# A change to a kernel

A Trainium2 kernel in raw Bass. Each change is traced through the code before it is run; then its result is given, and at the end why.

## The inputs

From the reference program:

~~~python
kernel_name = 'mk_flamingo_gated_d2_seqx_r4_f7d096'
~~~

The reference program's inputs, by name, type and shape:

~~~text
x: float32 [1, 2048, 256]
ctx_2048: float32 [1, 1601, 512]
mask_BxS2_if0: int32 [1, 1601]
mask_BxS2_ik0: int32 [1, 1601]
g_xattn: float32 [2]
g_ffn: float32 [2]
L0_xattn_W_in: float32 [256, 256]
L0_xattn_b_in: float32 [256]
L0_xattn_g_res: float32 [256]
L0_xattn_g_init: float32 [512]
L0_ffn_router_w: float32 [256, 8]
L0_ffn_router_b: float32 [8]
L0_ffn_w1: float32 [8, 256, 2048]
L0_ffn_w2: float32 [8, 1024, 256]
L1_xattn_b: float32 [1]
L1_ffn_rw1: float32 [256, 1024]
L1_ffn_rb1: float32 [1024]
L1_ffn_rw2: float32 [1024, 8]
L1_ffn_rb2: float32 [8]
L1_ffn_w1: float32 [8, 256, 1024]
L1_ffn_b1: float32 [8, 1024]
L1_ffn_w2: float32 [8, 1024, 256]
L1_ffn_b2: float32 [8, 256]
~~~

## The kernel

This version passes the check below. Parts that the changes do not touch are left out, as marked.

~~~python
from contextlib import ExitStack
import numpy as np
import concourse.bass as bass
from concourse import mybir
F32 = mybir.dt.float32
F32R = mybir.dt.float32r
I32 = mybir.dt.int32
U32 = mybir.dt.uint32
BF16 = mybir.dt.bfloat16
ALU = mybir.AluOpType
ACT = mybir.ActivationFunctionType
AX = mybir.AxisListType
P = 128
D = 256
T = 2048
NC = T // P
S2 = 1601
NK = 13
REM = S2 - 12 * P
E = 8
FF = 1024
NT0 = T // P + E - 1
NT1 = 2 * T // P + E - 1
EPS = 1e-5
MASKED = -1e30
BEYOND = -3e38
# ... lines 27 to 29 left out
C_N = 1346
SMN = 2960
# ... lines 32 to 55 left out
    def __init__(self, sem):
        self.sem, self.n = sem, 0
    def step(self, e, made):
        self.n += 1
        made.then_inc(self.sem, 1)
        e.wait_ge(self.sem, self.n)
def build(nc, cst, x, ctx_2048, plen, kmask, g_xattn, g_ffn, W_in, b_in, g_res, g_init, rw0, rb0, w01, w02,
          att_b, rw1, rb1, rw2, rb2, w11, w12, b12, out):
    es = ExitStack()
    with es:
        def sb(name, shape, dt=F32):
            return es.enter_context(nc.sbuf_tensor(name, shape, dt))[:, :]
        def sem(name):
            return es.enter_context(nc.semaphore(name))
        X = sb("X", [P, NC * D]).rearrange("p (c d) -> p c d", d=D)
        WS = [sb(f"WS{i}", [P, 6144]) for i in range(2)]
        KS = sb("KS", [P, E * NK * P], F32R).rearrange("p (h k) -> p h k", h=E)
        V = sb("V", [P, NK * D]).rearrange("p (c d) -> p c d", d=D)
        Z0 = sb("Z0", [P, 4096])
        Z1 = sb("Z1", [P, 4096])
        QS = [sb(f"QS{i}", [P, 2048], F32R).rearrange("p (h q) -> p h q", h=4) for i in range(2)]
        AK = [sb(f"AK{i}", [P, 1024], F32R).rearrange("p (h c) -> p h c", h=8) for i in range(2)]
        AU = [sb(f"AU{i}", [P, 512], F32R).rearrange("p (h c) -> p h c", h=4) for i in range(2)]
        MBH = sb("MBH", [P, 2 * NK], F32R)
        CT = sb("CT", [P, C_N])
        SM = sb("SM", [P, SMN])
        SI = sb("SI", [P, 128], I32)
        CK = Z1[:, 0:NK * D].rearrange("p (c d) -> p c d", d=D)
        PQ = es.enter_context(nc.psum_tensor("PQ", [P, 2048], F32))[:, :]
        PB = [PQ[:, 512 * i:512 * i + 512] for i in range(4)]
        PB += [es.enter_context(nc.psum_tensor(f"PB{i}", [P, 512], F32))[:, :] for i in range(4, 8)]
        def scratch(name, rows):
            return nc.dram_tensor(name, [rows, D], F32, kind="Internal").ap()
        dep_d, xs0, ys0, xs1, ys1 = (scratch(n, r) for n, r in (
            ("dep_d", NK * P), ("xs0", NT0 * P), ("ys0", NT0 * P), ("xs1", NT1 * P), ("ys1", NT1 * P)))
        at = [0]
        def sm(n):
            at[0] += n
            assert at[0] <= SMN, at[0]
            return SM[:, at[0] - n:at[0]]
        ident, ones = CT[:, C_ID:C_ID + P], CT[:, C_ONE:C_ONE + P]
        gates, tg, attb, gres = sm(4), sm(4), sm(1), sm(2)
        rw0s, rb0s, rb1s, rw2s, rb2s = sm(16), sm(8), sm(8), sm(64), sm(8)
        ssk, ssv, rs, mb = sm(NK), sm(NK), sm(NK), sm(NK)
        st6, mv, rst, rst2, nh = sm(NC * 6), sm(NC * 2), sm(NC), sm(NC), sm(16)
# ... lines 101 to 103 left out
        m1, m2, pr, tt, pos = sm(NC), sm(NC), sm(2 * NC), sm(NC), sm(2 * NC)
        cnt, nti, bi, bas = sm(E), sm(E), sm(E), sm(E)
        mxx, sc7 = sm(80), sm(280)
        plugi, posi, eidi, ntii, mski = SI[:, 0:16], SI[:, 16:48], SI[:, 48:88], SI[:, 88:96], SI[:, 96:109]
# ... lines 108 to 111 left out
        LOH = Z0[:, 2304:2304 + NK * P].rearrange("p (j q) -> p j q", q=P)
# ... lines 113 to 116 left out
        DR = [Z0[:, 1792 + 256 * i:2048 + 256 * i] for i in range(2)]
        zero = WS[1][:, 3072:5120]
        HIN = [WS[1][:, 256 * i:256 * i + 256] for i in range(4)]
        HT = [WS[1][:, 1024 + 256 * i:1280 + 256 * i] for i in range(4)]
        DG = [WS[1][:, 2048 + 256 * i:2304 + 256 * i] for i in range(4)]
        XN, XT = HIN, HT
        FXL = [Z0[:, 256 * i:256 * i + 256] for i in range(2)]
        FXT = [Z0[:, 512 + 256 * i:768 + 256 * i] for i in range(2)]
        FS = [Z0[:, 1024 + 512 * i:1536 + 512 * i] for i in range(4)]
        FY = [Z0[:, 3072 + 256 * i:3328 + 256 * i] for i in range(2)]
        FB = [Z0[:, 3584 + 256 * i:3840 + 256 * i] for i in range(2)]
        GR = [Z1[:, 256 * i:256 * i + 256] for i in range(8)]
        RW1 = Z0[:, 0:2048].rearrange("p (k n) -> p k n", k=2)
        QT = [Z0[:, 2048 + 128 * i:2176 + 128 * i] for i in range(2)]
        REC, OT = Z0[:, 2304:2816], Z0[:, 2816:3328]
        MP = [Z0[:, 3328 + 16 * i:3344 + 16 * i] for i in range(2)]
        MX = Z0[:, 3360:3364]
        PT = [Z1[:, 512 * i:512 * i + 512] for i in range(8)]
        PT += [WS[0][:, 2048 + 512 * i:2560 + 512 * i] for i in range(8)]
        ACC = [WS[i][:, 0:2048] for i in range(2)]
        PIECE = 402
        XR = [Z1[:, 256 * i:256 * i + 256] for i in range(4)]
        XG = [Z1[:, 1024 + 1024 * i:2048 + 1024 * i].rearrange("p (k q) -> p k q", k=2) for i in range(2)]
        HR = [Z1[:, 3072 + 512 * i:3584 + 512 * i] for i in range(2)]
        LT = Z0[0:8, 2048:2560]
# ... lines 142 to 147 left out
        d_sc = [[sem(f"d_sc{l}{i}") for i in range(4)] for l in range(2)]
        d_up = [[sem(f"d_up{l}{i}") for i in range(2)] for l in range(2)]
        d_down = [[sem(f"d_down{l}{i}") for i in range(2)] for l in range(2)]
        d_bias = [sem(f"d_bias{i}") for i in range(2)]
        d_xl = [[sem(f"d_xl{l}{i}") for i in range(2)] for l in range(2)]
        d_y = [[sem(f"d_y{l}{i}") for i in range(2)] for l in range(2)]
        d_gr = [[sem(f"d_gr{l}{i}") for i in range(8)] for l in range(2)]
        d_rw1, d_out = sem("d_rw1"), sem("d_out")
        v_pad, p_set, a_tg = sem("v_pad"), sem("p_set"), sem("a_tg")
        v_len, t_plg, v_loh, v_hst, v_cn, v_plug = (sem(n) for n in ("v_len", "t_plg", "v_loh", "v_hst", "v_cn", "v_plug"))
        a_ss, v_pw, p_pw = sem("a_ss"), sem("v_pw"), sem("p_pw")
        v_u, t_dep, v_dep, v_win = sem("v_u"), sem("t_dep"), sem("v_dep"), sem("v_win")
        v_hin, t_hin, a_ht, t_h, v_x1 = sem("v_hin"), sem("t_hin"), sem("a_ht"), sem("t_h"), sem("v_x1")
# ... lines 161 to 163 left out
        v_flag, t_flag, v_mbh, v_ka, t_ka = (sem(n) for n in ("v_flag", "t_flag", "v_mbh", "v_ka", "t_ka"))
        t_tr, a_tr, t_up, t_down, v_y = (
            [sem(f"{n}{l}") for l in range(2)] for n in ("t_tr", "a_tr", "t_up", "t_down", "v_y"))
        a_silu, v_h, a_h = sem("a_silu"), sem("v_h"), sem("a_h")
        v_x2, v_qn, p_q, t_q, a_q, t_pc, v_pc, v_m, t_m, a_m = (
            sem(n) for n in ("v_x2", "v_qn", "p_q", "t_q", "a_q", "t_pc", "v_pc", "v_m", "t_m", "a_m"))
        t_s, a_p, p_acc, t_v, v_rec, a_ot, v_ot, t_ot, v_x3 = (
            sem(n) for n in ("t_s", "a_p", "p_acc", "t_v", "v_rec", "a_ot", "v_ot", "t_ot", "v_x3"))
        t_xr, v_xr, v_xg, t_hr, a_hr, t_lm, v_lt, t_lt = (
            sem(n) for n in ("t_xr", "v_xr", "v_xg", "t_hr", "a_hr", "t_lm", "v_lt", "t_lt"))
        v_x4 = sem("v_x4")
        vc = Chain(sem("v_own"))
        pc = Chain(sem("p_own"))
        bank_of = {}
        def landed(i, slots):
            return 16 * (i // slots + 1)
        def val_done(n, kc, hh):
            before = 80 * n + 4 * kc + 4 * max(0, (kc - 1) // 2)
            return before + hh + (5 if kc and kc % 2 == 0 else 1)
        def acc_done(n, kc, hh):
            return 24 * n + 4 * (max(kc, 1) // 2) + hh + 1
        def on_pool(kc):
            return kc == 0 or kc % 2 == 1
        def interleaved(maxima, scores, values, attended, turned_out, into_x):
            side = iter(())
            for step in range(8 * NK + 1):
                n, kc = divmod(step, NK)
                if kc == 0:
                    side = maxima(n + 1) if n < 7 else iter(())
                    next(side, None)
                left = (5, 5, 6)[kc % 3] if kc < NK - 1 else 0
                if n < 8:
                    for hh in range(4):
                        scores(n, kc, hh)
                        if kc:
                            next(side, None)
                        if kc == 3 and hh == 1 and n:
                            into_x(n - 1)
                    for _ in range(left - (4 if kc else 0)):
                        next(side, None)
                if step:
                    m, j = divmod(step - 1, NK)
                    values(m, j)
                    if j == NK - 1:
                        attended(m)
                if kc == 2 and n and n < 8:
                    turned_out(n - 1)
            turned_out(7)
            into_x(7)
        block = es.enter_context(nc.Block())
        @block.tensor
        def _(e):
            def turned(ring, key, ins, done):
                b = ring["banks"][ring["n"] % len(ring["banks"])]
                ring["n"] += 1
                bank_of[key] = b
                if ring["free"].get(b):
                    e.wait_ge(*ring["free"][b])
                ring["free"][b] = done
                for i, v in enumerate(ins):
                    t = e.transpose(PB[b][:, i * P:i * P + P], v, ident)
                return t
# ... lines 226 to 246 left out
            for c in range(NC + 2):
                if c < NC:
# ... lines 249 to 254 left out
                    e.transpose(PB[4 + c % 2][:, 0:P], HIN[c % 4][:, 0:P], ident)
                    e.transpose(PB[4 + c % 2][:, P:2 * P], HIN[c % 4][:, P:2 * P], ident).then_inc(t_hin, 1)
                b = c - 1
                if 0 <= b < NC:
# ... lines 259 to 282 left out
            def ranks(l):
                n = E * NC * (1 + l)
                e.wait_ge(v_oh[l], 1)
                e.matmul(PB[4][:, 0:n], CT[:, C_U:C_U + P], OH[:, 0:n], start=True, stop=True)
                e.matmul(PB[5][:, 0:n], ones, OH[:, 0:n], start=True, stop=True).then_inc(t_rank[l], 1)
# ... lines 288 to 292 left out
            def experts(l, nt, ring, extra):
                up_n = 2 * FF if l == 0 else FF
                def turn_x(i):
                    e.wait_ge(d_xl[l][i % 2], landed(i, 2))
                    turned(ring, ("x", l, i), [FXL[i % 2][:, k * P:k * P + P] for k in range(2)],
                           (a_tr[l], ring["n"] + 1)).then_inc(t_tr[l], 1)
                    bank_of["xt", l, i] = ring["n"]
                def up(c):
                    i, n = divmod(c, 2)
                    w = WS[i % 2][:, 0:2 * up_n].rearrange("p (k n) -> p k n", k=2)
                    if n == 0:
                        e.wait_ge(a_tr[l], bank_of["xt", l, i])
                        e.wait_ge(d_up[l][i % 2], landed(i, 2))
                    if l == 0 and c >= 2:
                        e.wait_ge(v_h, c - 1)
                    if l == 1 and c >= 4:
                        e.wait_ge(a_h, c - 3)
                    for part in range(2 - l):
                        bank = PB[2 * (c % 2) + part] if l == 0 else PB[c % 4]
                        for j in range(4):
                            o = part * FF + (4 * n + j) * P
                            for k in range(2):
                                t = e.matmul(bank[:, j * P:j * P + P], w[:, k, o:o + P], FXT[i % 2][:, k * P:k * P + P],
                                             start=k == 0, stop=k == 1)
                        t.then_inc(t_up[l], 1)
                def down(c):
                    i, n = divmod(c, 2)
                    w = WS[i % 2][:, 4096:6144].rearrange("p (c n) -> p c n", c=8)
                    y = PB[6 + i % 2][:, 0:D]
                    e.wait_ge((v_h, a_h)[l], c + 1)
                    if n == 0:
                        e.wait_ge(d_down[l][i % 2], landed(i, 2))
                        if i >= 2:
                            e.wait_ge(v_y[l], i - 1)
                    for j in range(4):
                        t = e.matmul(y, FS[c % 4][:, j * P:j * P + P], w[:, 4 * n + j, :],
                                     start=n == 0 and j == 0, stop=n == 1 and j == 3)
                    t.then_inc(t_down[l], 1)
                turn_x(0)
                for c in range(2 * nt + 1):
                    if c < 2 * nt:
                        up(c)
                    if c % 2 == 0 and c // 2 + 1 < nt:
                        turn_x(c // 2 + 1)
                    if c >= 1:
                        down(c - 1)
                    extra(c)
            ring0 = {"banks": (4, 5), "n": 0, "free": {4: (v_flag, 3), 5: (v_flag, 3)}}
            def keys(c):
                if c % 2 == 0 and 1 <= c // 2 <= NK:
                    k = c // 2 - 1
                    e.wait_ge(v_ka, k + 1)
                    for f in range(2):
                        t = turned(ring0, ("k", k, f), [AK[k % 2][:, 4 * f + h, :].bitcast(F32) for h in range(4)],
                                   (a_tr[0], ring0["n"] + 1))
                        t.then_inc(t_tr[0], 1)
                        bank_of["kt", k, f] = ring0["n"]
            experts(0, NT0, ring0, keys)
            ring = {"banks": (4, 5, 3), "n": 0, "free": dict(ring0["free"])}
            def maxima(n):
                hf = n % 2
                q = QS[n % 2]
                def turn_q(t4):
                    j = 4 * n + t4
                    e.wait_ge(p_q, j + 1)
                    turned(ring, ("q", j), [AK[j % 2][:, h, :].bitcast(F32) for h in range(4)],
                           (a_q, j + 1)).then_inc(t_q, 1)
                def turn_m(t4):
                    j = 4 * n + t4
                    e.wait_ge(v_m, j + 1)
                    turned(ring, ("m", j), [AU[j % 2][:, h, :].bitcast(F32) for h in range(4)],
                           (a_m, j + 1)).then_inc(t_m, 1)
                turn_q(0)
                yield
                for t4 in range(4):
                    e.wait_ge(a_q, 4 * n + t4 + 1)
                    for i in range(16):
                        h, s = divmod(i, 4)
                        r = 16 * (4 * n + t4) + i
                        b = ring["banks"][ring["n"] % 3]
                        ring["n"] += 1
                        bank_of["pc", r] = b
                        if ring["free"].get(b):
                            e.wait_ge(*ring["free"][b])
                        ring["free"][b] = (v_pc, r + 1)
                        e.matmul(PB[b][:, 0:PIECE], q[:, h, t4 * P:t4 * P + P],
                                 KS[:, 4 * hf + h, s * PIECE:(s + 1) * PIECE], start=True,
                                 stop=True).then_inc(t_pc, 1)
                        if i == 6 and t4 < 3:
                            turn_q(t4 + 1)
                        if i == 8 and t4:
                            turn_m(t4 - 1)
                        yield
                turn_m(3)
            def scores(n, kc, hh):
                g = 52 * n + 4 * kc + hh
                if kc == 0 and hh == 0:
                    e.wait_ge(a_m, 4 * n + 4)
                if g >= 3:
                    e.wait_ge(a_p, g - 2)
                e.matmul(PB[g % 3], KS[:, 4 * (n % 2) + hh, kc * P:kc * P + P], QS[n % 2][:, hh, :],
                         start=True, stop=True).then_inc(t_s, 1)
            def summed(n, kc, start, stop, src):
                for hh in range(4):
                    e.matmul(PB[7][32 * hh:32 * hh + 32, :], ones[:, 0:32], src(hh), start=start, stop=stop,
                             tile_position=(0, 32 * hh)).then_inc(t_v, 1)
            def values(n, kc):
                hf = n % 2
                g = 52 * n + 4 * kc
                e.wait_ge(a_p, g + 4)
                if kc == 0 and n:
                    e.wait_ge(a_ot, n)
                for hh in range(4):
                    e.matmul(PB[6][32 * hh:32 * hh + 32, :], V[:, kc, (4 * hf + hh) * 32:(4 * hf + hh) * 32 + 32],
                             PT[(g + hh) % 16], start=kc == 0, stop=kc == NK - 1,
                             tile_position=(0, 32 * hh)).then_inc(t_v, 1)
                if not on_pool(kc):
                    if kc == 2 and n:
                        e.wait_ge(v_rec, n)
                    summed(n, kc, kc == 2, False, lambda hh: PT[(g + hh) % 16])
                if kc == NK - 1:
                    e.wait_ge(p_acc, acc_done(n, NK - 2, 3))
                    summed(n, kc, False, True, lambda hh: ACC[n % 2][:, 512 * hh:512 * hh + 512])
            def turned_out(n):
                e.wait_ge(v_ot, n + 1)
                turned(ring, ("o", n), [OT[:, j * P:j * P + P] for j in range(4)], (v_x3, n + 1)).then_inc(t_ot, 1)
            for _ in maxima(0):
                pass
            interleaved(maxima, scores, values, lambda n: None, turned_out, lambda n: None)
            def lm(g, f):
                m = 8 * g + f
                e.wait_ge(a_hr, m + 1)
                if f == 0 and g:
                    e.wait_ge(v_lt, g)
                e.matmul(PB[6][0:8, :], rw2s[:, 8 * f:8 * f + 8], HR[m % 2], start=f == 0, stop=f == 7).then_inc(t_lm, 1)
            for g in range(4):
# ... lines 429 to 433 left out
                for f in range(9):
                    if f < 8:
                        m = 8 * g + f
                        if f == 0:
                            e.wait_ge(v_xg, 4 * g + 4)
                        if m == 0:
                            e.wait_ge(d_rw1, 16)
                            e.wait_ge(a_p, 416)
                            e.wait_ge(v_rec, 8)
                            e.wait_ge(a_ot, 8)
                        if m >= 3:
                            e.wait_ge(a_hr, m - 2)
                        for k in range(2):
                            t = e.matmul(PB[m % 3], RW1[:, k, f * P:f * P + P], XG[g % 2][:, k, :], start=k == 0,
                                         stop=k == 1)
# ... lines 449 to 461 left out
        def _(e):
            def stats(c):
                vc.step(e, e.bn_stats(st6[:, 6 * c:6 * c + 6], X[:, c, :]))
                e.bn_aggr(mv[:, 2 * c:2 * c + 2], st6[:, 6 * c:6 * c + 6]).then_inc(vc.sem, 1)
                vc.n += 1
            def inv_std(a=0, b=NC):
                e.wait_ge(vc.sem, vc.n)
                e.tensor_scalar(rst[:, a:b], var[:, a:b], EPS, None, ALU.add).then_inc(v_pw, 1)
            e.memset(CK[:, 12, :], 0.0).then_inc(v_pad, 1)
            e.memset(V[:, 12, :], 0.0).then_inc(v_pad, 1)
# ... lines 472 to 512 left out
            def evac_dep(c):
                e.wait_ge(t_dep, c + 1)
                if c >= 2:
                    e.wait_ge(d_dep[c % 2], landed(c - 2, 2))
                e.tensor_tensor(DR[c % 2], PB[6 + c % 2][:, 0:D], bIB, ALU.add).then_inc(v_dep, 1)
# ... lines 518 to 561 left out
                def pick(k, m, done=None):
                    vc.step(e, e.tensor_reduce(m, l3, AX.X, ALU.max))
                    vc.step(e, e.tensor_tensor(a3, l3, m.unsqueeze(2).broadcast_to([P, NC, E]), ALU.is_lt))
                    vc.step(e, e.scalar_tensor_tensor(a3, a3, 100.0, iota, ALU.mult, ALU.add))
                    vc.step(e, e.tensor_reduce(tt, a3, AX.X, ALU.min))
                    vc.step(e, e.tensor_tensor(oh[:, k * NC:(k + 1) * NC, :], iota,
                                               tt.unsqueeze(2).broadcast_to([P, NC, E]), ALU.is_equal))
# ... lines 569 to 633 left out
            def experts(l, nt, extra):
                def gated(c):
                    h = FS[c % 4]
                    e.wait_ge(t_up[l], 2 * c + 2)
                    e.wait_ge(a_silu, c + 1)
                    e.tensor_tensor(h, h, PB[2 * (c % 2) + 1], ALU.mult).then_inc(v_h, 1)
                def out_row(i):
                    y = PB[6 + i % 2][:, 0:D]
                    e.wait_ge(t_down[l], 2 * i + 2)
                    if i >= 2:
                        e.wait_ge(d_y[l][i % 2], landed(i - 2, 2))
                    if l == 0:
                        e.tensor_copy(FY[i % 2], y).then_inc(v_y[l], 1)
                    else:
                        e.wait_ge(d_bias[i % 2], landed(i, 2))
                        e.tensor_tensor(FY[i % 2], y, FB[i % 2], ALU.add).then_inc(v_y[l], 1)
                for c in range(2 * nt + 1):
                    if c < 2 * nt and l == 0:
                        gated(c)
                    if c >= 2 and c % 2 == 0:
                        out_row((c - 2) // 2)
                    extra(c)
            def keys(c):
                if c % 2 == 1 and c // 2 < NK:
# ... lines 658 to 662 left out
                    if k >= 2:
                        e.wait_ge(t_tr[0], bank_of["kt", k - 2, 1])
                    e.tensor_copy(a[:, :, 0:32], k3).then_inc(vc.sem, 1)
                    vc.n += 1
                    e.tensor_copy(a[:, :, 32:64], k3)
                    for j, o in ((0, 96), (1, 98)):
                        e.tensor_copy(a[:, :, o:o + 1], MBH[:, j * NK + k:j * NK + k + 1].bitcast(F32)
                                      .unsqueeze(1).broadcast_to([P, E, 1]))
                    e.wait_ge(vc.sem, vc.n)
                    e.tensor_tensor(a[:, :, 64:96], k3, a[:, :, 0:32].bitcast(F32), ALU.subtract).then_inc(v_ka, 1)
            experts(0, NT0, keys)
            def added(g):
                for c in range(4 * g, 4 * g + 4):
                    e.wait_ge(d_gr[0][c % 8], landed(c, 8))
                    e.scalar_tensor_tensor(X[:, c, :], GR[c % 8], pr[:, c:c + 1], X[:, c, :], ALU.mult,
                                           ALU.add).then_inc(v_x2, 1)
                    e.wait_ge(v_x2, c + 1)
                    stats(c)
            def query_norms(a, b):
                e.tensor_scalar(rst2[:, a:b], rst[:, a:b], flag[:, 2:3], None, ALU.mult).then_inc(v_qn, 1)
            def split(j):
                au = AU[j % 2]
                mp = MP[j % 2].rearrange("p (h s) -> p h s", s=4)
                e.wait_ge(v_pc, 16 * j + 16)
                if j >= 2:
                    e.wait_ge(t_m, j - 1)
                e.tensor_reduce(MX, mp, AX.X, ALU.max)
                vc.step(e, e.tensor_reduce(au[:, :, 97:98], mp, AX.X, ALU.max))
                e.tensor_tensor(au[:, :, 99:100], MX.unsqueeze(2), au[:, :, 97:98].bitcast(F32),
                                ALU.subtract).then_inc(v_m, 1)
            def maxima(n):
                yield
                for t4 in range(4):
                    j = 4 * n + t4
                    for i in range(16):
                        r = 16 * j + i
                        e.wait_ge(t_pc, r + 1)
                        if i == 0 and j >= 2:
                            e.wait_ge(v_m, j - 1)
                        e.tensor_reduce(MP[j % 2][:, i:i + 1], PB[bank_of["pc", r]][:, 0:PIECE], AX.X,
                                        ALU.max).then_inc(v_pc, 1)
                        if i == 15:
                            split(j)
                        yield
            def attended(n):
                e.wait_ge(t_v, 80 * n + 80)
                e.reciprocal(REC, PB[7]).then_inc(v_rec, 1)
                e.wait_ge(v_rec, n + 1)
                e.wait_ge(a_ot, n + 1)
                e.tensor_tensor(OT, OT, REC, ALU.mult).then_inc(v_ot, 1)
            def into_x(n):
                qg, hf = divmod(n, 2)
                e.wait_ge(t_ot, n + 1)
                v = X[:, 4 * qg:4 * qg + 4, hf * P:hf * P + P]
                e.scalar_tensor_tensor(v, PB[bank_of["o", n]].rearrange("p (c d) -> p c d", c=4), tg[:, 1:2], v, ALU.mult,
                                       ALU.add).then_inc(v_x3, 1)
                if hf:
                    e.wait_ge(v_x3, n + 1)
                    for c in range(4 * qg, 4 * qg + 4):
                        stats(c)
            added(0)
            inv_std(0, 4)
            e.wait_ge(p_pw, 5)
            query_norms(0, 4)
            for i, _ in enumerate(maxima(0)):
                if i in (8, 20, 32):
                    added((i + 4) // 12)
            inv_std(4, NC)
            e.wait_ge(p_pw, 6)
            query_norms(4, NC)
            interleaved(maxima, lambda *a: None, lambda *a: None, attended, lambda n: None, into_x)
            inv_std()
            e.wait_ge(p_pw, 7)
            e.wait_ge(t_v, 640)
            for g in range(4):
                for t4 in range(4):
                    c = 4 * g + t4
# ... lines 740 to 746 left out
                    e.tensor_copy(XG[g % 2][:, :, t4 * P:t4 * P + P],
                                  PB[bank_of["xr", c]][:, 0:D].rearrange("p (k q) -> p k q", k=2)).then_inc(v_xg, 1)
                e.wait_ge(t_lm, 8 * g + 8)
                if g:
# ... lines 751 to 755 left out
            for c in range(NC):
                if c >= 4:
                    e.wait_ge(d_sc[1][c % 4], 2 * landed(c - 4, 4))
                e.tensor_scalar(XR[c % 4], X[:, c, :], mean[:, c:c + 1], rst[:, c:c + 1], ALU.subtract,
                                ALU.mult).then_inc(v_xs[1], 1)
            experts(1, NT1, lambda c: None)
            for c in range(NC):
                for k in range(2):
                    s = (2 * c + k) % 8
                    e.wait_ge(d_gr[1][s], landed(c, 4))
                    e.scalar_tensor_tensor(X[:, c, :], GR[s], pr[:, k * NC + c:k * NC + c + 1], X[:, c, :], ALU.mult,
                                           ALU.add).then_inc(v_x4, 1)
                    e.wait_ge(v_x4, 2 * c + k + 1)
        @block.scalar
        def _(e):
# ... lines 771 to 802 left out
            def experts(l, nt, extra):
                def turn_x(i):
                    e.wait_ge(t_tr[l], bank_of["xt", l, i])
                    if i >= 2:
                        e.wait_ge(t_up[l], (2 - l) * 2 * (i - 1))
                    e.activation(FXT[i % 2], PB[bank_of["x", l, i]][:, 0:D], ACT.Copy).then_inc(a_tr[l], 1)
                def gated(c):
                    i, n = divmod(c, 2)
                    e.wait_ge(t_up[l], 2 * c + 1 if l == 0 else c + 1)
                    if c >= 4:
                        e.wait_ge(t_down[l], c - 3)
                    if l == 0:
                        e.activation(FS[c % 4], PB[2 * (c % 2)], ACT.Silu).then_inc(a_silu, 1)
                    else:
                        for j in range(4):
                            o = 2 * FF + 4 * n + j
                            t = e.activation(FS[c % 4][:, j * P:j * P + P], PB[c % 4][:, j * P:j * P + P], ACT.Silu,
                                             bias=WS[i % 2][:, o:o + 1])
                        t.then_inc(a_h, 1)
                turn_x(0)
                for c in range(2 * nt + 1):
                    if c < 2 * nt:
                        gated(c)
                    if c % 2 == 0 and c // 2 + 1 < nt:
                        turn_x(c // 2 + 1)
                    extra(c)
            def keys(c):
                if c % 2 == 0 and 1 <= c // 2 <= NK:
                    k = c // 2 - 1
                    for f in range(2):
                        e.wait_ge(t_tr[0], bank_of["kt", k, f])
                        e.activation(KS[:, 4 * f:4 * f + 4, k * P:k * P + P],
                                     PB[bank_of["k", k, f]].rearrange("p (h k) -> p h k", h=4),
                                     ACT.Copy).then_inc(a_tr[0], 1)
            experts(0, NT0, keys)
            def maxima(n):
                q = QS[n % 2]
                def turn_q(t4):
                    j = 4 * n + t4
                    e.wait_ge(t_q, j + 1)
                    if n >= 2 and t4 == 0:
                        e.wait_ge(t_s, 52 * (n - 1))
                    e.activation(q[:, :, t4 * P:t4 * P + P], PB[bank_of["q", j]].rearrange("p (h k) -> p h k", h=4),
                                 ACT.Copy).then_inc(a_q, 1)
                def turn_m(t4):
                    j = 4 * n + t4
                    e.wait_ge(t_m, j + 1)
                    e.activation(q[96:128, :, t4 * P:t4 * P + P],
                                 PB[bank_of["m", j]][96:128, :].rearrange("p (h k) -> p h k", h=4),
                                 ACT.Copy).then_inc(a_m, 1)
                turn_q(0)
                yield
                for t4 in range(4):
                    for i in range(16):
                        if i == 6 and t4 < 3:
                            turn_q(t4 + 1)
                        if i == 8 and t4:
                            turn_m(t4 - 1)
                        yield
                turn_m(3)
            def scores(n, kc, hh):
                g = 52 * n + 4 * kc + hh
                e.wait_ge(t_s, g + 1)
                if g >= 16:
                    m, rest = divmod(g - 16, 52)
                    k, h = divmod(rest, 4)
                    e.wait_ge(t_v, val_done(m, k, h))
                    if on_pool(k):
                        e.wait_ge(p_acc, acc_done(m, k, h))
                else:
                    e.wait_ge(v_x2, NC)
                e.activation(PT[g % 16], PB[g % 3], ACT.Exp).then_inc(a_p, 1)
            def attended(n):
                e.wait_ge(t_v, 80 * n + 80)
                if n:
                    e.wait_ge(t_ot, n)
                e.activation(OT, PB[6], ACT.Copy).then_inc(a_ot, 1)
            for _ in maxima(0):
                pass
            interleaved(maxima, scores, lambda *a: None, attended, lambda n: None, lambda n: None)
            for m in range(32):
                f = m % 8
                e.wait_ge(t_hr, m + 1)
                if m >= 2:
# ... lines 887 to 892 left out
        def _(e):
# ... lines 894 to 903 left out
            for t in AK:
                e.memset(t[:, :, 97:98].bitcast(F32), -1.0).then_inc(p_set, 1)
                e.memset(t[:, :, 99:100].bitcast(F32), -1.0).then_inc(p_set, 1)
            def power(v, n):
                e.wait_ge(v_pw, n)
                e.tensor_tensor(v, v, nh[:, 0:v.shape[1]], ALU.pow).then_inc(p_pw, 1)
            power(rs, 1)
            power(rst, 2)
            power(rst2, 3)
            e.wait_ge(v_plug, 1)
            e.wait_ge(d_dep[0], landed(NK - 1, 2))
            e.wait_ge(d_dep[1], landed(NK - 2, 2))
            for c in range(NC):
                if c >= 4:
                    e.wait_ge(v_x1, c - 3)
                e.indirect_dma_start(DG[c % 4], None, dep_d, bass.IndirectOffsetOnAxis(
                    ap=plugi[:, c:c + 1].bitcast(U32), axis=0)).then_inc(d_dg[c % 4], 16)
            power(rst, 4)
            e.wait_ge(v_pos[0], 1)
            e.wait_ge(d_clear[0], 48)
            for c in range(NC):
                e.wait_ge(v_xs[0], c + 1)
                e.indirect_dma_start(xs0, bass.IndirectOffsetOnAxis(ap=posi[:, c:c + 1].bitcast(U32), axis=0),
                                     XN[c % 4], None).then_inc(d_sc[0][c % 4], 16)
            def fetched(g):
                for c in range(4 * g, 4 * g + 4):
                    if c >= 8:
                        e.wait_ge(v_x2, c - 7)
                    e.indirect_dma_start(GR[c % 8], None, ys0, bass.IndirectOffsetOnAxis(
                        ap=posi[:, c:c + 1].bitcast(U32), axis=0)).then_inc(d_gr[0][c % 8], 16)
            e.wait_ge(d_y[0][0], landed(NT0 - 1, 2))
            e.wait_ge(d_y[0][1], landed(NT0 - 2, 2))
            e.wait_ge(v_y[0], NT0)
            def queries(j):
                n, t4 = divmod(j, 4)
                qg, hf = divmod(n, 2)
                c = 4 * qg + t4
                a, qt = AK[j % 2], QT[j % 2]
                q3 = qt.rearrange("p (h d) -> p h d", h=4)
                e.wait_ge(v_qn, 2 if qg else 1)
                if j < 2:
                    e.wait_ge(t_tr[0], bank_of["kt", NK - 1, 1])
                    for o, v in ((96, 1.0), (97, 0.0), (98, 1.0), (99, 0.0)):
                        e.memset(a[:, 0:4, o:o + 1].bitcast(F32), v)
                else:
                    e.wait_ge(t_q, j - 1)
                pc.step(e, e.tensor_scalar(qt, X[:, c, hf * P:hf * P + P], mean[:, c:c + 1], rst2[:, c:c + 1],
                                           ALU.subtract, ALU.mult))
                e.tensor_copy(a[:, 0:4, 64:96], q3)
                pc.step(e, e.tensor_copy(a[:, 0:4, 0:32], q3))
                e.tensor_tensor(a[:, 0:4, 32:64], q3, a[:, 0:4, 0:32].bitcast(F32), ALU.subtract).then_inc(p_q, 1)
            fetched(0)
            fetched(1)
            power(rst[:, 0:4], 5)
            queries(0)
            queries(1)
            fetched(2)
            fetched(3)
            queries(2)
            queries(3)
            power(rst[:, 4:NC], 6)
            queries(4)
            queries(5)
            def maxima(n):
                yield
                for t4 in range(4):
                    for i in range(16):
                        if i == 2 and t4 == 0:
                            queries(4 * n + 2)
                        if i == 6 and t4 < 3 and 4 * n + t4 + 3 < 32:
                            queries(4 * n + t4 + 3)
                        yield
            def scores(n, kc, hh):
                if not on_pool(kc) or kc == 0:
                    return
                g = 52 * n + 4 * kc + hh
                acc = ACC[n % 2][:, 512 * hh:512 * hh + 512]
                e.wait_ge(a_p, g + 1)
                if kc == 1:
                    if n >= 2:
                        e.wait_ge(t_v, 80 * (n - 1))
                    e.tensor_tensor(acc, PT[(g - 4) % 16], PT[g % 16], ALU.add).then_inc(p_acc, 1)
                else:
                    e.wait_ge(p_acc, acc_done(n, kc - 2, hh))
                    e.tensor_tensor(acc, acc, PT[g % 16], ALU.add).then_inc(p_acc, 1)
            interleaved(maxima, scores, lambda *a: None, lambda n: None, lambda n: None, lambda n: None)
            power(rst, 7)
            e.wait_ge(v_pos[1], 1)
            e.wait_ge(d_clear[1], 80)
            for c in range(NC):
                e.wait_ge(v_xs[1], c + 1)
                for k in range(2):
                    j = k * NC + c
                    e.indirect_dma_start(xs1, bass.IndirectOffsetOnAxis(ap=posi[:, j:j + 1].bitcast(U32), axis=0),
                                         XR[c % 4], None).then_inc(d_sc[1][c % 4], 16)
            e.wait_ge(d_y[1][0], landed(NT1 - 1, 2))
            e.wait_ge(d_y[1][1], landed(NT1 - 2, 2))
            for c in range(NC):
                if c >= 4:
                    e.wait_ge(v_x4, 2 * (c - 4) + 2)
                for k in range(2):
                    s = (2 * c + k) % 8
                    j = k * NC + c
                    e.indirect_dma_start(GR[s], None, ys1, bass.IndirectOffsetOnAxis(
                        ap=posi[:, j:j + 1].bitcast(U32), axis=0)).then_inc(d_gr[1][s], 16)
        @block.sync
        def _(e):
# ... lines 1011 to 1028 left out
            def experts(l, nt, xs, ys, w_up, w_down):
                up_n = 4 * FF if l == 0 else 2 * FF + 8
                regs = {}
                def load_up(i):
                    if i >= 2:
                        e.wait_ge(t_up[l], (2 - l) * 2 * (i - 1))
                        if l == 1:
                            e.wait_ge(a_h, 2 * (i - 1))
                    regs[i] = e.value_load(eidi[0:1, i:i + 1], min_val=0, max_val=E - 1)
                    e.dma_start(WS[i % 2][:, 0:up_n], w_up[bass.ds(regs[i] * P, P), :]).then_inc(d_up[l][i % 2], 16)
                def load_down(i):
                    if i >= 2:
                        e.wait_ge(t_down[l], 2 * (i - 2) + 2)
                    e.dma_start(WS[i % 2][:, 4096:6144], w_down[bass.ds(regs[i] * P, P), :]).then_inc(d_down[l][i % 2], 16)
                    if l == 1:
                        if i >= 2:
                            e.wait_ge(v_y[l], i - 1)
                        e.dma_start(FB[i % 2], b12[bass.ds(regs[i], 1), :].partition_broadcast(P)
                                    ).then_inc(d_bias[i % 2], 16)
                def load_x(i):
                    if i >= 2:
                        e.wait_ge(t_tr[l], bank_of["xt", l, i - 2])
                    e.dma_start(FXL[i % 2], xs[i * P:(i + 1) * P, :]).then_inc(d_xl[l][i % 2], 16)
                for i in range(2):
                    load_x(i)
                    load_up(i)
                    load_down(i)
                load_x(2)
                for c in range(1, 2 * nt + 1):
                    i = c // 2
                    if c % 2:
                        if i + 2 < nt:
                            load_up(i + 2)
                        if i + 3 < nt:
                            load_x(i + 3)
                    else:
                        if i + 1 < nt:
                            load_down(i + 1)
                        e.wait_ge(v_y[l], i)
                        e.dma_start(ys[(i - 1) * P:i * P, :], FY[(i - 1) % 2]).then_inc(d_y[l][(i - 1) % 2], 16)
# ... lines 1069 to 1084 left out
def kernel(x, ctx_2048, mask_BxS2_if0, mask_BxS2_ik0, g_xattn, g_ffn, L0_xattn_W_in, L0_xattn_b_in, L0_xattn_g_res,
# ... lines 1086 to 1089 left out
    def arr(a, *shape):
        return np.ascontiguousarray(np.asarray(a).reshape(shape))
    def by_partition(a, n):
        a = np.asarray(a).reshape(-1)
        r = np.zeros(n * P, a.dtype)
        r[:a.size] = a
        return np.ascontiguousarray(r.reshape(n, P).T)
    def blocks(w, k):
        w = np.asarray(w)
        return np.ascontiguousarray(w.reshape(E, k, P, -1).transpose(0, 2, 1, 3).reshape(E * P, -1))
# ... lines 1100 to 1127 left out
    for name, a in ins.items():
        arrays["in_" + name] = a
        args[name] = nc.dram_tensor("in_" + name, a.shape, mybir.dt.from_np(a.dtype), kind="ExternalInput").ap()
    out = nc.dram_tensor("out_0", (T, D), F32, kind="ExternalOutput").ap()
# ... lines 1132 to 1135 left out
~~~

## The check

Each version is built for the chip and then run in the instruction-level simulator with its race detector on. The run must end, and the outputs must be finite and agree with the reference within bounds. A version can fail by a data race, a semaphore race, a deadlock, NaN or inf, wrong values, a read of memory that it has not written, or a refusal by the build. The simulator fills memory that was never written with NaN and refuses most reads of bytes that still belong to an earlier tile.

## Change 1, to the kernel above

~~~diff
--- before.py
+++ after.py
@@ -131,6 +131,8 @@
         REC, OT = Z0[:, 2304:2816], Z0[:, 2816:3328]
         MP = [Z0[:, 3328 + 16 * i:3344 + 16 * i] for i in range(2)]
         MX = Z0[:, 3360:3364]
+        RT = Z0[:, 3368:3384]
+        GR0 = [WS[1][:, 2048 + 256 * i:2304 + 256 * i] for i in range(NC)]
         PT = [Z1[:, 512 * i:512 * i + 512] for i in range(8)]
         PT += [WS[0][:, 2048 + 512 * i:2560 + 512 * i] for i in range(8)]
         ACC = [WS[i][:, 0:2048] for i in range(2)]
@@ -151,7 +153,7 @@
         d_bias = [sem(f"d_bias{i}") for i in range(2)]
         d_xl = [[sem(f"d_xl{l}{i}") for i in range(2)] for l in range(2)]
         d_y = [[sem(f"d_y{l}{i}") for i in range(2)] for l in range(2)]
-        d_gr = [[sem(f"d_gr{l}{i}") for i in range(8)] for l in range(2)]
+        d_gr = [[sem(f"d_gr{l}{i}") for i in range((NC, 8)[l])] for l in range(2)]
         d_rw1, d_out = sem("d_rw1"), sem("d_out")
         v_pad, p_set, a_tg = sem("v_pad"), sem("p_set"), sem("a_tg")
         v_len, t_plg, v_loh, v_hst, v_cn, v_plug = (sem(n) for n in ("v_len", "t_plg", "v_loh", "v_hst", "v_cn", "v_plug"))
@@ -167,8 +169,8 @@
         a_silu, v_h, a_h = sem("a_silu"), sem("v_h"), sem("a_h")
         v_x2, v_qn, p_q, t_q, a_q, t_pc, v_pc, v_m, t_m, a_m = (
             sem(n) for n in ("v_x2", "v_qn", "p_q", "t_q", "a_q", "t_pc", "v_pc", "v_m", "t_m", "a_m"))
-        t_s, a_p, p_acc, t_v, v_rec, a_ot, v_ot, t_ot, v_x3 = (
-            sem(n) for n in ("t_s", "a_p", "p_acc", "t_v", "v_rec", "a_ot", "v_ot", "t_ot", "v_x3"))
+        t_s, a_p, p_acc, t_v, a_ot, a_rec, t_rec, v_rt, t_ot, v_ot, v_x3 = (
+            sem(n) for n in ("t_s", "a_p", "p_acc", "t_v", "a_ot", "a_rec", "t_rec", "v_rt", "t_ot", "v_ot", "v_x3"))
         t_xr, v_xr, v_xg, t_hr, a_hr, t_lm, v_lt, t_lt = (
             sem(n) for n in ("t_xr", "v_xr", "v_xg", "t_hr", "a_hr", "t_lm", "v_lt", "t_lt"))
         v_x4 = sem("v_x4")
@@ -197,7 +199,7 @@
                         scores(n, kc, hh)
                         if kc:
                             next(side, None)
-                        if kc == 3 and hh == 1 and n:
+                        if kc == 2 and hh == 1 and n:
                             into_x(n - 1)
                     for _ in range(left - (4 if kc else 0)):
                         next(side, None)
@@ -206,7 +208,7 @@
                     values(m, j)
                     if j == NK - 1:
                         attended(m)
-                if kc == 2 and n and n < 8:
+                if kc == 1 and n:
                     turned_out(n - 1)
             turned_out(7)
             into_x(7)
@@ -408,14 +410,18 @@
                              tile_position=(0, 32 * hh)).then_inc(t_v, 1)
                 if not on_pool(kc):
                     if kc == 2 and n:
-                        e.wait_ge(v_rec, n)
+                        e.wait_ge(v_rt, n)
                     summed(n, kc, kc == 2, False, lambda hh: PT[(g + hh) % 16])
                 if kc == NK - 1:
                     e.wait_ge(p_acc, acc_done(n, NK - 2, 3))
                     summed(n, kc, False, True, lambda hh: ACC[n % 2][:, 512 * hh:512 * hh + 512])
             def turned_out(n):
-                e.wait_ge(v_ot, n + 1)
-                turned(ring, ("o", n), [OT[:, j * P:j * P + P] for j in range(4)], (v_x3, n + 1)).then_inc(t_ot, 1)
+                e.wait_ge(a_rec, n + 1)
+                for j in range(4):
+                    t = e.transpose(PB[7][:, j * P:j * P + P], REC[:, j * P:j * P + P], ident)
+                t.then_inc(t_rec, 1)
+                e.wait_ge(a_ot, n + 1)
+                turned(ring, ("o", n), [OT[:, j * P:j * P + P] for j in range(4)], (v_ot, n + 1)).then_inc(t_ot, 1)
             for _ in maxima(0):
                 pass
             interleaved(maxima, scores, values, lambda n: None, turned_out, lambda n: None)
@@ -439,7 +445,7 @@
                         if m == 0:
                             e.wait_ge(d_rw1, 16)
                             e.wait_ge(a_p, 416)
-                            e.wait_ge(v_rec, 8)
+                            e.wait_ge(v_rt, 8)
                             e.wait_ge(a_ot, 8)
                         if m >= 3:
                             e.wait_ge(a_hr, m - 2)
@@ -671,13 +677,11 @@
                     e.wait_ge(vc.sem, vc.n)
                     e.tensor_tensor(a[:, :, 64:96], k3, a[:, :, 0:32].bitcast(F32), ALU.subtract).then_inc(v_ka, 1)
             experts(0, NT0, keys)
-            def added(g):
-                for c in range(4 * g, 4 * g + 4):
-                    e.wait_ge(d_gr[0][c % 8], landed(c, 8))
-                    e.scalar_tensor_tensor(X[:, c, :], GR[c % 8], pr[:, c:c + 1], X[:, c, :], ALU.mult,
-                                           ALU.add).then_inc(v_x2, 1)
-                    e.wait_ge(v_x2, c + 1)
-                    stats(c)
+            def added(c):
+                e.wait_ge(d_gr[0][c], 16)
+                e.scalar_tensor_tensor(X[:, c, :], GR0[c], pr[:, c:c + 1], X[:, c, :], ALU.mult, ALU.add).then_inc(v_x2, 1)
+                e.wait_ge(v_x2, c + 1)
+                stats(c)
             def query_norms(a, b):
                 e.tensor_scalar(rst2[:, a:b], rst[:, a:b], flag[:, 2:3], None, ALU.mult).then_inc(v_qn, 1)
             def split(j):
@@ -703,34 +707,42 @@
                                         ALU.max).then_inc(v_pc, 1)
                         if i == 15:
                             split(j)
+                        if n == 1:
+                            rest_of_x(16 * t4 + i)
                         yield
-            def attended(n):
-                e.wait_ge(t_v, 80 * n + 80)
-                e.reciprocal(REC, PB[7]).then_inc(v_rec, 1)
-                e.wait_ge(v_rec, n + 1)
-                e.wait_ge(a_ot, n + 1)
-                e.tensor_tensor(OT, OT, REC, ALU.mult).then_inc(v_ot, 1)
+            def rest_of_x(piece):
+                if piece % 2 == 0 and piece < 24:
+                    added(4 + piece // 2)
+                if piece == 24:
+                    inv_std(4, NC)
+                if piece == 36:
+                    e.wait_ge(p_pw, 6)
+                    query_norms(4, NC)
             def into_x(n):
                 qg, hf = divmod(n, 2)
+                e.wait_ge(t_rec, n + 1)
+                e.reciprocal(RT, PB[7].rearrange("p (g d) -> p g d", d=32)[:, :, 0]).then_inc(v_rt, 1)
                 e.wait_ge(t_ot, n + 1)
+                e.wait_ge(v_rt, n + 1)
+                e.tensor_tensor(OT.rearrange("p (g d) -> p g d", d=32),
+                                PB[bank_of["o", n]].rearrange("p (g d) -> p g d", d=32),
+                                RT.unsqueeze(2).broadcast_to([P, 16, 32]), ALU.mult).then_inc(v_ot, 1)
+                e.wait_ge(v_ot, n + 1)
                 v = X[:, 4 * qg:4 * qg + 4, hf * P:hf * P + P]
-                e.scalar_tensor_tensor(v, PB[bank_of["o", n]].rearrange("p (c d) -> p c d", c=4), tg[:, 1:2], v, ALU.mult,
+                e.scalar_tensor_tensor(v, OT.rearrange("p (c d) -> p c d", c=4), tg[:, 1:2], v, ALU.mult,
                                        ALU.add).then_inc(v_x3, 1)
                 if hf:
                     e.wait_ge(v_x3, n + 1)
                     for c in range(4 * qg, 4 * qg + 4):
                         stats(c)
-            added(0)
+            for c in range(4):
+                added(c)
             inv_std(0, 4)
             e.wait_ge(p_pw, 5)
             query_norms(0, 4)
-            for i, _ in enumerate(maxima(0)):
-                if i in (8, 20, 32):
-                    added((i + 4) // 12)
-            inv_std(4, NC)
-            e.wait_ge(p_pw, 6)
-            query_norms(4, NC)
-            interleaved(maxima, lambda *a: None, lambda *a: None, attended, lambda n: None, into_x)
+            for _ in maxima(0):
+                pass
+            interleaved(maxima, lambda *a: None, lambda *a: None, lambda n: None, lambda n: None, into_x)
             inv_std()
             e.wait_ge(p_pw, 7)
             e.wait_ge(t_v, 640)
@@ -869,14 +881,13 @@
                     e.wait_ge(t_v, val_done(m, k, h))
                     if on_pool(k):
                         e.wait_ge(p_acc, acc_done(m, k, h))
-                else:
-                    e.wait_ge(v_x2, NC)
                 e.activation(PT[g % 16], PB[g % 3], ACT.Exp).then_inc(a_p, 1)
             def attended(n):
                 e.wait_ge(t_v, 80 * n + 80)
                 if n:
-                    e.wait_ge(t_ot, n)
+                    e.wait_ge(v_x3, n)
                 e.activation(OT, PB[6], ACT.Copy).then_inc(a_ot, 1)
+                e.activation(REC, PB[7], ACT.Copy).then_inc(a_rec, 1)
             for _ in maxima(0):
                 pass
             interleaved(maxima, scores, lambda *a: None, attended, lambda n: None, lambda n: None)
@@ -927,10 +938,8 @@
                                      XN[c % 4], None).then_inc(d_sc[0][c % 4], 16)
             def fetched(g):
                 for c in range(4 * g, 4 * g + 4):
-                    if c >= 8:
-                        e.wait_ge(v_x2, c - 7)
-                    e.indirect_dma_start(GR[c % 8], None, ys0, bass.IndirectOffsetOnAxis(
-                        ap=posi[:, c:c + 1].bitcast(U32), axis=0)).then_inc(d_gr[0][c % 8], 16)
+                    e.indirect_dma_start(GR0[c], None, ys0, bass.IndirectOffsetOnAxis(
+                        ap=posi[:, c:c + 1].bitcast(U32), axis=0)).then_inc(d_gr[0][c], 16)
             e.wait_ge(d_y[0][0], landed(NT0 - 1, 2))
             e.wait_ge(d_y[0][1], landed(NT0 - 2, 2))
             e.wait_ge(v_y[0], NT0)
@@ -953,25 +962,21 @@
                 pc.step(e, e.tensor_copy(a[:, 0:4, 0:32], q3))
                 e.tensor_tensor(a[:, 0:4, 32:64], q3, a[:, 0:4, 0:32].bitcast(F32), ALU.subtract).then_inc(p_q, 1)
             fetched(0)
-            fetched(1)
             power(rst[:, 0:4], 5)
             queries(0)
             queries(1)
-            fetched(2)
-            fetched(3)
-            queries(2)
-            queries(3)
-            power(rst[:, 4:NC], 6)
-            queries(4)
-            queries(5)
+            for g in range(1, 4):
+                fetched(g)
+            for j in range(2, 6):
+                queries(j)
             def maxima(n):
                 yield
                 for t4 in range(4):
                     for i in range(16):
-                        if i == 2 and t4 == 0:
-                            queries(4 * n + 2)
-                        if i == 6 and t4 < 3 and 4 * n + t4 + 3 < 32:
-                            queries(4 * n + t4 + 3)
+                        if n == 1 and t4 == 2 and i == 0:
+                            power(rst[:, 4:NC], 6)
+                        if i == 6 and 4 * n + t4 + 2 < 32:
+                            queries(4 * n + t4 + 2)
                         yield
             def scores(n, kc, hh):
                 if not on_pool(kc) or kc == 0:
~~~

### Trace

1. Hunks in order.
- `RT = Z0[:, 3368:3384]`, and `GR0`, sixteen 256-wide slots in WS[1][2048:6144].
- `d_gr[0]` grows from 8 to 16 semaphores.
- `v_rec` goes; `a_rec`, `t_rec`, `v_rt` come.
- `interleaved`: `into_x(n-1)` moves to kc 2, hh 1; `turned_out(n-1)` to the end of kc 1.
- PE: PB[7] is guarded by `v_rt`; `turned_out` transposes REC into PB[7] and raw OT into a ring bank freed by `v_ot`.
- Vector: `added(c)` per chunk; chunks 4..15 run inside `maxima(1)`; `attended` goes; `into_x` normalises after the transpose.
- ACT: loses `wait_ge(v_x2, NC)`, waits `v_x3` instead of `t_ot`, copies PB[7] to REC.
- Pool: unthrottled `fetched`, `power(...,6)` moved, queries rescheduled.

2. Does RT collide? MX ends at 3364, and RT spans 3368 to 3384, inside old FY[1] (3328:3584). FY[1] leaves by DMA; Pool waits on both `d_y[0]` before `fetched`, and vector's first RT write follows `t_rec`, which follows `p_q`. No collision.

3. Does GR0 fit, and is it free? Slot 15 is 5888:6144, the end of the 6144-wide WS[1]. Its last layer-0 users are the matmuls of tile 21. Pool waits `v_y[0]` at NT0 = 23, whose last increment follows `t_down` 46, so both the weight reads and their loads are over. ACC[1] is WS[1][0:2048] and PT[8..15] are in WS[0]: disjoint. The next writers are layer 1's weight loads. Sync's lines before that call are left out, but `load_x(0)` comes first on the queue and reads xs1, scattered after vector's attention. Reuse looks ordered by the printed dataflow.

4. What went with ACT's `v_x2` wait? It kept PT[0..3] (Z1) off GR slots still being read. Layer 0 no longer puts GR in Z1. Other earlier Z1 use (CK) is before the experts finish; ACT's first exp waits `t_s` 1, which follows PE's `a_m` 4 and `p_q`, which follows Pool's `v_qn` wait and vector's whole expert loop. WS[0] weight reads precede the score matmuls on PE, and the Trainium skill states that matmuls complete in program order. The wait is not needed.

5. PB[7] for n = 0 to 1. `summed` ends with `t_v` 80. ACT waits 80, copies PB[6] to OT (`a_ot` 1), PB[7] to REC (`a_rec` 1). PE waits `a_rec` 1 before its four transposes into PB[7], then `t_rec` 1. Vector waits `t_rec` 1, reads PB[7], `v_rt` 1. PE's next `summed` is `values(1,2)` in step kc 3, waiting `v_rt` 1. `values(1,0)` touches only PB[6], after `a_ot` 1. Every two-engine pair on the bank is ordered. The transposes use `start`-style overwrites and the next group starts with start=True per quadrant, so stale bits do not matter.

6. REC and OT reuse. ACT's `attended(1)` waits `v_x3` 1. That came after vector waited `t_rec` 1, `t_ot` 1, `v_ot` 1, so PE's reads of REC and OT and vector's read of OT are done. Vector's overwrite of OT waits `t_ot`. RT is rewritten only after the preceding `v_ot` wait.

7. Layout. Block j of REC transposed puts sum[hh, query] at column 128j + 32hh + r. Group g = 4j + hh, `[:, :, 0]` picks one copy, [P,16]. OT transposed has the same group order, d within 32. The product with RT broadcast over 32 is right, and c = j, d = 128 for the X slice. The tensor_tensor has one PSUM input and one SBUF; reciprocal reads PSUM and writes SBUF. Both legal.

8. Could the ring deadlock now that 'o' is freed by `v_ot`? Three banks. PE pieces per step: kc 0 takes i = 0..4, kc 1 takes 5..9, then `turned_out` takes bank B. In kc 2, hh 0 issues i = 10 and hh 1 issues i = 11 in the other two banks; `turn_q` comes at i = 6 and `turn_m` at i = 8 in later t4, so neither falls here. Piece i = 12 needs B and waits `v_ot`. Vector reaches `into_x` after consuming i = 11 and does not need i = 12. It closes with no spare bank: one more ring use in that gap would lock up.

9. Does `a_rec` block PE? ACT's `attended(n-1)` sits at kc 0 of n, waiting `t_v` 80n, issued by PE in that same step before kc 1 scores, and `v_x3` n-1, from vector at kc 2 of n-1. For the end, step 104 runs values(7,12) and attended(7), then `turned_out(7)`, `into_x(7)`. No cycle.

10. Vector's late additions. `fetched(0)` precedes `power(...,5)`, so added(0..3) see `d_gr[0][0..3]` at 16. `fetched(1..3)` are issued after queries(1), which need only `v_qn` 1. In `maxima(1)` even pieces 0..22 give added(4..15): twelve chunks, 4 + 11 = 15 last. Piece 24 raises `v_pw` 6; Pool piece 32 (t4 2, i 0) waits it and raises `p_pw` 6; vector piece 36 waits that and raises `v_qn` 2; Pool piece 38 runs queries(8), the first with qg 1. Could Pool stuck at piece 32 (kc 6) starve others? It has finished accumulations kc 1, 3, 5; ACT at kc 6 reuses k 2, at kc 7 k 3, both covered. Vector's piece 24 falls in kc 4.

11. Queries coverage. Upfront 0..5; `maxima(1)` gives 6, 7, 8, 9; `maxima(7)` gives 30, 31. All 32 once. PE's j = 6 turn at piece 22 needs queries(6), Pool piece 6, which waits `t_q` 5, from the turn of j = 4 at the start. queries(7), Pool piece 22, waits `t_q` 6, PE piece 6; PE needs it at piece 38. queries(9) at piece 54 waits `t_q` 8, from piece 38. Upfront queries(5) waits `t_q` 4, from `maxima(0)`, which depends only on vector and ACT. No hang.

12. X and mean hazards. Queries 0..7 read chunks 0..3 while vector writes chunks 4..15: disjoint, mv likewise. `into_x(0)` writes X[:, 0:4, 0:128] in n = 1, after queries 0..3; stats on chunks 0..3 come at n = 2, after j = 7 was turned.

13. Names and counts. Printed uses of `v_rec` are all replaced; left-out lines cannot be checked. Semaphores rise by 10; the printed ones number below the 256 on the core, of which some are reserved, and few lines of them are left out.

14. Weighing: no fault was found. The riskiest access is PB[7] serving as sum bank and transpose target, closed by `e.wait_ge(a_rec, n + 1)` and `e.wait_ge(v_rt, n)`; next is the exactly full ring of step 8. The forecast is a pass, with residual doubt in the left-out lines.

Verdict before the run: it passes the check (chance of passing: 86 in 100).

### Result

The version passed the check. It also gave the right result on a Trainium2 chip.

## Why change 1 passed

A near version failed with a semaphore race:

~~~text
SemaphoreRace: DVE (I-7452) waits for semaphore $143 d_gr04 >= 16, which can be met by Pool (I-12041) (incremented it to 16) and also by Pool (I-12065) (incremented it to 32): on hardware the wait may pass after either.
~~~

From that version to this one:

~~~diff
--- before.py
+++ after.py
@@ -154,5 +154,5 @@
         d_xl = [[sem(f"d_xl{l}{i}") for i in range(2)] for l in range(2)]
         d_y = [[sem(f"d_y{l}{i}") for i in range(2)] for l in range(2)]
-        d_gr = [[sem(f"d_gr{l}{i}") for i in range(8)] for l in range(2)]
+        d_gr = [[sem(f"d_gr{l}{i}") for i in range((NC, 8)[l])] for l in range(2)]
         d_rw1, d_out = sem("d_rw1"), sem("d_out")
         v_pad, p_set, a_tg = sem("v_pad"), sem("p_set"), sem("a_tg")
@@ -679,5 +679,5 @@
             experts(0, NT0, keys)
             def added(c):
-                e.wait_ge(d_gr[0][c % 8], landed(c, 8))
+                e.wait_ge(d_gr[0][c], 16)
                 e.scalar_tensor_tensor(X[:, c, :], GR0[c], pr[:, c:c + 1], X[:, c, :], ALU.mult, ALU.add).then_inc(v_x2, 1)
                 e.wait_ge(v_x2, c + 1)
@@ -940,5 +940,5 @@
                 for c in range(4 * g, 4 * g + 4):
                     e.indirect_dma_start(GR0[c], None, ys0, bass.IndirectOffsetOnAxis(
-                        ap=posi[:, c:c + 1].bitcast(U32), axis=0)).then_inc(d_gr[0][c % 8], 16)
+                        ap=posi[:, c:c + 1].bitcast(U32), axis=0)).then_inc(d_gr[0][c], 16)
             e.wait_ge(d_y[0][0], landed(NT0 - 1, 2))
             e.wait_ge(d_y[0][1], landed(NT0 - 2, 2))
~~~

The place most easily broken is the fetch of the layer-0 expert rows from `ys0`. The change deletes `if c >= 8: e.wait_ge(v_x2, c - 7)`, which in the passing kernel held the second gather on a semaphore until vector had consumed the first. Giving `GR0` sixteen slots removes the buffer reuse, but not by itself the semaphore reuse.

`d_gr[0]` therefore also grows to `range((NC, 8)[l])`, with `e.wait_ge(d_gr[0][c], 16)` on vector and `.then_inc(d_gr[0][c], 16)` on Pool: one gather, one wait, one semaphore.

The near version kept `d_gr[0][c % 8]`. Chunks 4 and 12 then share d_gr04, and Pool issues both without waiting for `added(4)`; the message names exactly a wait >= 16 with increments to 16 and to 32. Slots 0 to 3 escape: `fetched(2)` follows `queries(0)`, whose `v_qn` wait comes after `added(0)` to `added(3)`.

The deciding rule is in the message, and the Trainium skill's DMA page gives the chip's side: two DMAs in flight on one semaphore can fill the count with a mix of engine completions. By that page the near version is a hazard on hardware too; no chip run of it is shown.

The moved PB[7] and OT traffic is ordered by `t_v`, `a_ot`, `a_rec`, `t_rec`, `v_rt`, `t_ot`, `v_ot` and `v_x3`.

The trace in hindsight. The forecast was right. Two clauses say "only" too freely: in step 10 queries(0) and queries(1) also wait for `t_tr[0]`, and in step 11 the turns of `maxima(0)` also wait for `p_q` from Pool's own queries(0) to queries(3), which come earlier on Pool and so cannot hang queries(5). Steps 5, 6 and 8 carry the PSUM side: the `t_v` total of 80 and pieces 10, 11 and 12 recount correctly. Step 10 has the twelve late chunks right, but the trace never asks what the removed `v_x2` throttle did for the semaphores. Step 1 only lists the growth of `d_gr[0]` to sixteen, and step 14 omits it from the risks, so the closing line was never used. Step 3's reuse of WS[1] by layer 1 and step 13's semaphore total lean on left-out lines; the pass and the chip run settle that neither stopped this version.

To carry over. When a wait that throttled reuse of a DMA buffer is removed because the buffer got more slots, check that the completion semaphores grew as well, so that no wait for one gather's count can be met in part by a gather it does not count that may be in flight with the first.
